# A change to a kernel

A Trainium2 kernel in Tile. Each change is traced through the code before it is run; then its result is given, and at the end why.

## The inputs

The reference program's inputs, by name, type and shape:

~~~text
x: float32 [384, 1024]
src: int32 [12672]
dst: int32 [12672]
edge_type_5: int32 [12672]
edge_type_6: int32 [12672]
L0_gnn_edge_type_weights: float32 [4]
L0_gnn_wq: float32 [1024, 1024]
L0_gnn_bq: float32 [1024]
L0_gnn_wk: float32 [1024, 1024]
L0_gnn_bk: float32 [1024]
L0_gnn_wv: float32 [1024, 1024]
L0_gnn_bv: float32 [1024]
L0_gnn_wiq: float32 [1024, 1024]
L0_gnn_biq: float32 [1024]
L0_gnn_wik: float32 [1024, 1024]
L0_gnn_bik: float32 [1024]
L0_gnn_wiv: float32 [1024, 1024]
L0_gnn_biv: float32 [1024]
L0_gnn_wo: float32 [1024, 1024]
L0_gnn_bo: float32 [1024]
L1_gnn_w_in: float32 [1024, 768]
L1_gnn_b_in: float32 [768]
L1_gnn_basis: float32 [2, 4, 768, 768]
L1_gnn_comp: float32 [2, 6, 4]
L1_gnn_root: float32 [2, 768, 768]
L1_gnn_conv_bias: float32 [2, 768]
L1_gnn_bn_gamma: float32 [2, 768]
L1_gnn_bn_beta: float32 [2, 768]
L1_gnn_w_out: float32 [768, 1024]
L1_gnn_b_out: float32 [1024]
L1_gnn_ln_gamma: float32 [1024]
L1_gnn_ln_beta: float32 [1024]
~~~

## The kernel

This version passes the check below.

~~~python
import math
from contextlib import ExitStack
import numpy as np
import concourse.bass as bass
import concourse.tile as tile
from concourse import mybir
from concourse._compat import with_exitstack
F32 = mybir.dt.float32
F16 = mybir.dt.float16
BF16 = mybir.dt.bfloat16
I32 = mybir.dt.int32
AF = mybir.ActivationFunctionType
ALU = mybir.AluOpType
P = 128
N = 384
NT = N // P
E = 12672
EC = E // P
D = 1024
KD = D // P
H = 16
HD = D // H
DC = 768
KC = DC // P
R = 6
B = 4
L = 2
LN_EPS = 1e-5
BN_EPS = 1e-5
NEG = -1e30
MT = 4
PER = 27
PAD = MT * PER
PIECES = (0, 3, 6, 9, 12, 15, 18, 21, 24, PER)
MCELLS, ACELLS = N * N, N * R * N
BQ, BK, BV, BIQ, BIK, BIV, B_IN, CB, GAM, BET, NCOL = 0, 8, 16, 24, 32, 40, 48, 54, 66, 78, 90
R_BO, R_BOUT, R_LNG, R_LNB = range(4)
@with_exitstack
def gnn_kernel(ctx: ExitStack, tc: tile.TileContext, out, x, edges, chunks, cols, rows, small,
               wq, wk, wv, wiq, wik, wiv, wo, w_in, basis, root, w_out):
    nc = tc.nc
    PSUM = bass.MemoryType.PSUM
    ctx.enter_context(tc.manual_schedule(engines={mybir.EngineType.PE, mybir.EngineType.Pool, mybir.EngineType.SP,
                                                  mybir.EngineType.DVE}))
    const = ctx.enter_context(tc.tile_pool(name="const", bufs=1))
    wpool = ctx.enter_context(tc.tile_pool(name="wpool", bufs=5))
    keep = ctx.enter_context(tc.tile_pool(name="keep", bufs=1))
    tiny = ctx.enter_context(tc.tile_pool(name="tiny", bufs=4))
    tables = ctx.enter_context(tc.tile_pool(name="tables", bufs=1, space=bass.MemoryType.DRAM))
    psum = ctx.enter_context(tc.tile_pool(name="psum", bufs=1, space=PSUM))
    ring = list(range(8))
    def bank(i, name):
        return psum.tile([P, 512], F32, tag=f"bank{i}", name=name)
    def next_bank(name, among=range(8)):
        i = next(i for i in ring if i in among)
        ring.remove(i)
        ring.append(i)
        return bank(i, name)
    def wload(src, name):
        w = wpool.tile([P, *src.shape[1:]], F32, tag="w", name=name)
        nc.sync.dma_start(w, src)
        return w
    turn = [0]
    def evacuate(dst, src, bias=None, relu=False):
        turn[0] ^= 1
        if turn[0]:
            if relu:
                nc.scalar.activation(dst, src, AF.Relu, bias=0.0 if bias is None else bias)
            elif bias is not None:
                nc.scalar.activation(dst, src, AF.Identity, bias=bias)
            else:
                nc.scalar.copy(dst, src)
        elif relu:
            if bias is None:
                nc.vector.tensor_scalar(dst, src, 0.0, None, ALU.max)
            else:
                nc.vector.tensor_scalar(dst, src, bias, 0.0, ALU.add, ALU.max)
        elif bias is not None:
            nc.vector.tensor_scalar(dst, src, bias, None, ALU.add)
        else:
            nc.vector.tensor_copy(dst, src)
    x_sb = keep.tile([P, NT, D], F32, name="x_sb")
    for t in range(NT):
        nc.sync.dma_start(x_sb[:, t, :], x[t * P:(t + 1) * P, :])
    cols_sb = const.tile([P, NCOL], F32, name="cols_sb")
    nc.scalar.dma_start(cols_sb, cols)
    small_sb = const.tile([P, 52], F32, name="small_sb")
    jp = const.tile([P, P], I32, name="jp")
    nc.gpsimd.iota(jp, pattern=[[1, P]], base=0, channel_multiplier=-1)
    ident = const.tile([P, P], F32, name="ident")
    nc.vector.tensor_scalar(ident, jp, 0.0, None, ALU.is_equal)
    ones = const.tile([P, P], F32, name="ones")
    nc.gpsimd.memset(ones, 1.0)
    hT = keep.tile([P, KD, N], F32, tag="hT", name="hT")
    mask8 = keep.tile([P, NT, N], F32, name="mask8")
    def row_sums(src):
        st = tiny.tile([P, 2, 6], F32, tag="st", name="st")
        for j in range(2):
            nc.vector.bn_stats(st[:, j, :], src(j))
        return st
    def row_spread(st):
        mv = tiny.tile([P, 2], F32, tag="mv", name="mv")
        nc.vector.bn_aggr(mv, st.rearrange("p a b -> p (a b)"))
        sd = tiny.tile([P, 1], F32, tag="sd", name="sd")
        nc.vector.tensor_scalar(sd, mv[:, 1:2], LN_EPS, None, ALU.add)
        nc.scalar.activation(sd, sd, AF.Sqrt)
        return mv, sd
    def spread_of_x(t):
        return row_spread(row_sums(lambda j: x_sb[:, t, j * 512:(j + 1) * 512]))
    def norm(t, h, mv, sd):
        nc.vector.reciprocal(sd, sd)
        nc.vector.tensor_scalar(h, x_sb[:, t, :], mv[:, 0:1], sd, ALU.subtract, ALU.mult)
    def relu_T(dst, t, h, turns=None):
        for k in range(0, KD, 4):
            ps = next_bank("ps_h")
            for j in range(4):
                nc.tensor.transpose(ps[:, j * P:(j + 1) * P], h[:, (k + j) * P:(k + j + 1) * P], ident)
            if turns is not None:
                turn[0] = turns
            evacuate(dst[:, k:k + 4, t * P:(t + 1) * P], ps.rearrange("p (k n) -> p k n", k=4), relu=True)
    mtab = [tables.tile([MCELLS + P, 1], F32, name=f"mtab{i}") for i in range(MT)]
    atab = [tables.tile([ACELLS + P, 1], F32, name=f"atab{i}") for i in range(2)]
    keys_d = tables.tile([PAD, P], I32, name="keys_d")
    def edge_steps(ep):
        nat = ep.tile([EC, 3, P], I32, name="nat")
        nc.sync.dma_start(nat, chunks)
        edges_i = ep.tile([P, 4, EC], I32, name="edges_i")
        nc.sync.dma_start(edges_i, edges)
        none = ep.tile([P, NT * N], F32, name="none")
        nc.gpsimd.memset(none, 8.0 * NEG)
        zero = ep.tile([P, NT * N], F32, name="zero")
        nc.gpsimd.memset(zero, 0.0)
        yield
        cell_n = ep.tile([EC, P], F32, name="cell_n")
        nc.vector.scalar_tensor_tensor(cell_n, nat[:, 0, :], float(N), nat[:, 1, :], ALU.mult, ALU.add)
        keys_n = ep.tile([EC, P], I32, name="keys_n")
        nc.vector.scalar_tensor_tensor(keys_n, cell_n, 8.0, nat[:, 2, :], ALU.mult, ALU.add)
        nc.gpsimd.dma_start(keys_d[:EC], keys_n)
        own = ep.tile([P, 2, PAD], F32, name="own")
        sr = ep.tile([P, EC], F32, name="sr")
        key = ep.tile([P, EC], F32, name="key")
        nc.vector.scalar_tensor_tensor(own[:, 0, :EC], edges_i[:, 0, :], float(N), edges_i[:, 1, :], ALU.mult, ALU.add)
        nc.vector.scalar_tensor_tensor(key, own[:, 0, :EC], 8.0, edges_i[:, 3, :], ALU.mult, ALU.add)
        nc.vector.scalar_tensor_tensor(sr, edges_i[:, 0, :], float(R), edges_i[:, 3, :], ALU.mult, ALU.add)
        nc.vector.scalar_tensor_tensor(own[:, 1, :EC], sr, float(N), edges_i[:, 1, :], ALU.mult, ALU.add)
        part = ep.tile([P, 1], F32, name="part")
        nc.vector.tensor_scalar(part, jp[:, 0:1], -1.0, None, ALU.mult)
        away = ep.tile([P, 2, PAD], F32, name="away")
        for i, n in ((0, MCELLS), (1, ACELLS)):
            nc.vector.tensor_scalar(away[:, i, :EC], own[:, i, :EC], part, -1.0, ALU.subtract, ALU.mult)
            nc.vector.tensor_scalar(away[:, i, :EC], away[:, i, :EC], float(n), None, ALU.add)
        later = ep.tile([P, P], F32, name="later")
        nc.vector.tensor_scalar(later, jp, 0.0, None, ALU.is_gt)
        weigh = ep.tile([P, P], F32, name="weigh")
        nc.vector.tensor_scalar(weigh, later, 1023.0, 1.0, ALU.mult, ALU.add)
        nc.sync.dma_start(small_sb, small.to_broadcast([P, 52]))
        for i in range(MT):
            nc.sync.dma_start(mtab[i][:MCELLS, :].rearrange("(p f) o -> p (f o)", p=P), none)
        sp = ep.tile([P, 3, 4], F32, name="sp")
        nc.vector.scalar_tensor_tensor(sp[:, 0, :], small_sb[:, 0:4], -1.0, small_sb[:, 0:4], ALU.mult, ALU.min)
        nc.scalar.activation(sp[:, 0, :], sp[:, 0, :], AF.Exp)
        nc.vector.tensor_scalar(sp[:, 0, :], sp[:, 0, :], 1.0, None, ALU.add)
        nc.scalar.activation(sp[:, 0, :], sp[:, 0, :], AF.Ln)
        nc.vector.scalar_tensor_tensor(sp[:, 1, :], small_sb[:, 0:4], 0.0, sp[:, 0, :], ALU.max, ALU.add)
        nc.vector.tensor_scalar(sp[:, 2, :], sp[:, 1, :], 8.0, None, ALU.mult)
        code = ep.tile([P, EC], I32, name="code")
        nc.vector.tensor_scalar(code, edges_i[:, 2, :], 3.0, None, ALU.add)
        nc.vector.tensor_scalar(code, code, 3, None, ALU.bitwise_and)
        pick = ep.tile([P, EC], F32, name="pick")
        m_val = const.tile([P, EC], F32, name="m_val")
        nc.vector.tensor_scalar(m_val, code, 0.0, sp[:, 2, 0:1], ALU.is_equal, ALU.mult)
        for k in range(1, 4):
            nc.vector.tensor_scalar(pick, code, float(k), sp[:, 2, k:k + 1], ALU.is_equal, ALU.mult)
            nc.vector.tensor_tensor(m_val, m_val, pick, ALU.add)
        count = const.tile([P, 2, PAD], F32, name="count")
        at = const.tile([P, 2, PAD], I32, name="at")
        def tables_in(r):
            return MT if r < EC - (MT - 1) * PER else MT - 1
        def find_cells(p):
            r0, r1 = PIECES[p:p + 2]
            nt = tables_in(r0)
            row = ep.tile([P, 2, MT * 3, P], I32, tag="row", name="row", bufs=3)[:, :, :nt * (r1 - r0)]
            nc.sync.dma_start(row[:, 1].rearrange("p (j c) n -> p j (c n)", j=nt),
                              keys_d.rearrange("(j c) n -> j (c n)", j=MT)[None, :nt, r0 * P:r1 * P]
                              .to_broadcast([P, nt, (r1 - r0) * P]))
            nc.vector.tensor_scalar(row[:, 0], row[:, 1], 3, None, ALU.logical_shift_right)
            def rounds(v):
                return v.rearrange("p (j c) -> p j c", j=MT)[:, :nt, r0:r1]
            def find(i, mine, times, least):
                for n in range(nt * (r1 - r0)):
                    c = n // (r1 - r0) * PER + r0 + n % (r1 - r0)
                    same = ep.tile([P, P], F32, tag="same", name="same", bufs=2)
                    nc.vector.scalar_tensor_tensor(same, row[:, i, n, :], mine[:, c:c + 1], times,
                                                   ALU.is_equal, ALU.mult, accum_out=count[:, i, c:c + 1])
                off = ep.tile([P, MT, 3], F32, tag="off", name="off", bufs=2)[:, :nt, :]
                nc.vector.scalar_tensor_tensor(off, rounds(count[:, i, :]), least, rounds(away[:, i, :]),
                                               ALU.is_ge, ALU.mult)
                nc.vector.tensor_tensor(rounds(at[:, i, :]), off, rounds(own[:, i, :]), ALU.add)
            find(0, own[:, 0, :], later, 1.0)
            return lambda: find(1, key, weigh, 1024.0)
        def put_mask(c):
            nc.gpsimd.indirect_dma_start(mtab[c // PER][:, :], bass.IndirectOffsetOnAxis(at[:, 0, c:c + 1], 0),
                                         m_val[:, c:c + 1], None)
        def put_count():
            i, c = next(counts)
            nc.gpsimd.indirect_dma_start(atab[0 if i < 9 else i % 2][:, :],
                                         bass.IndirectOffsetOnAxis(at[:, 1, c:c + 1], 0),
                                         count[:, 1, c:c + 1], None, compute_op=ALU.add)
        def clear(i, r):
            nc.sync.dma_start(atab[i][:ACELLS, :].rearrange("(r p f) o -> r p (f o)", p=P, r=R)[r], zero)
        counts = enumerate(j * PER + r for r in range(PER) for j in range(tables_in(r)))
        def put_rounds(p):
            for r in range(*PIECES[p:p + 2]):
                for j in range(tables_in(r)):
                    put_mask(j * PER + r)
                for _ in range(r // 9):
                    put_count()
        rest = [find_cells(p) for p in range(3)]
        put_rounds(0)
        put_rounds(1)
        for find_more in rest:
            find_more()
        for step in range(2, 18):
            yield
            for i in {5: (0,), 6: (1,), 7: (2, 3), 8: (4, 5)}.get(step, (step - 4,) if 10 <= step < 16 else ()):
                clear(i // R, i % R)
            if step in (6, 8, 10, 12, 14, 16):
                find_cells(step // 2)()
            for p in {3: (2,), 9: (3,), 10: (4,), 11: (5,), 16: (6, 7), 17: (8,)}.get(step, ()):
                put_rounds(p)
        yield
        for i in range(EC - 9 - 2 * 9):
            put_count()
            if i == 1:
                V = [mask8] + [ep.tile([P, NT, N], F32, name=f"V{j}") for j in range(1, MT)]
                for v, tab in zip(V, mtab):
                    nc.gpsimd.dma_start(v, tab[:MCELLS, :].rearrange("(t p d) o -> p t (d o)", p=P, t=NT))
                for v in V[1:]:
                    given = ep.tile([P, NT, N], F32, tag="given", name="given")
                    nc.vector.tensor_scalar(given, v, 4.0 * NEG, None, ALU.is_gt)
                    nc.vector.copy_predicated(mask8, given.bitcast(I32), v)
                for n in range(NT):
                    blk = mask8[:, n, n * P:(n + 1) * P]
                    bare = ep.tile([P, P], F32, tag="bare", name="bare", bufs=2)
                    nc.vector.scalar_tensor_tensor(bare, blk, 4.0 * NEG, ident, ALU.is_lt, ALU.mult)
                    nc.vector.copy_predicated(blk, bare.bitcast(I32), sp[:, 2, 3:4].to_broadcast([P, P]))
    A = None
    def mix(l, b, r, dst):
        w = small_sb[:, 4 + (l * R + r) * B + b:][:, :1]
        if r == 0:
            nc.vector.tensor_scalar(dst, A[:, r], w, None, ALU.mult)
        else:
            nc.vector.scalar_tensor_tensor(dst, A[:, r], w, dst, ALU.mult, ALU.add)
    def mix_relation(l, r, At):
        for b in range(B):
            mix(l, b, r, At[:, b])
    def relation_steps(pool, tabs):
        def add_up(r):
            s = pool.tile([P, N], F32, tag="sum", name="sum", bufs=3)
            nc.gpsimd.tensor_tensor(s, A[:, r, 0, :], A[:, r, 1, :], ALU.add)
            nc.gpsimd.tensor_tensor(s, s, A[:, r, 2, :], ALU.add)
            return s
        for r in range(R):
            nc.gpsimd.dma_start(A[:, r], tabs[1][r], accum_op=ALU.add)
        sums = [add_up(0), add_up(1)]
        for r in range(R):
            yield
            ps = next_bank("ps_cnt")
            nc.tensor.matmul(ps[:, :N], ones, sums[r], start=True, stop=True)
            rn = pool.tile([P, N], F32, tag="rn", name="rn", bufs=2)
            nc.vector.tensor_scalar(rn, ps[:, :N], 1.0, None, ALU.max)
            nc.vector.reciprocal(rn, rn)
            nc.gpsimd.tensor_tensor(A[:, r], A[:, r], rn[:, None, :].to_broadcast([P, NT, N]), ALU.mult)
            if r + 2 < R:
                sums.append(add_up(r + 2))
            if r:
                mix_relation(0, r - 1, At)
        yield
        mix_relation(0, R - 1, At)
    with ExitStack() as inner:
        ap = inner.enter_context(tc.tile_pool(name="attn", bufs=2))
        def act_tile(name):
            return ap.tile([P, KD, N], F32, tag="T", name=name, bufs=4)
        def project(w, src, bias, name):
            dst = act_tile(name)
            for part in range(4):
                wt_ = wload(w[part], f"w_{name}")
                for o in range(2):
                    oc = part * 2 + o
                    ps = next_bank(f"ps_{name}")
                    for k in range(KD):
                        nc.tensor.matmul(ps[:, :N], wt_[:, k, o * P:(o + 1) * P], src[:, k, :],
                                         start=(k == 0), stop=(k == KD - 1))
                    nc.scalar.activation(dst[:, oc, :], ps[:, :N], AF.Identity,
                                         bias=cols_sb[:, bias + oc:bias + oc + 1])
                fill(1)
            return dst
        def fill(n):
            for _ in range(n):
                if next(steps, "end") == "end":
                    break
        boB = ap.tile([P, D], F32, name="boB", bufs=1)
        with tc.tile_pool(name="edge", bufs=1, side="right") as ep:
            xn = ap.tile([P, NT, D], F32, tag="T", name="xn", bufs=4)
            with tc.manual_schedule(engines={mybir.EngineType.Activation}):
                ms = spread_of_x(0)
                for t in range(NT):
                    if t + 1 < NT:
                        st = row_sums(lambda j: x_sb[:, t + 1, j * 512:(j + 1) * 512])
                    norm(t, xn[:, t, :], *ms)
                    if t + 1 < NT:
                        ms = row_spread(st)
                    relu_T(hT, t, xn[:, t, :], 0 if t < NT - 1 else None)
            steps = edge_steps(ep)
            q = project(wq, hT, BQ, "q")
            q2 = project(wiq, q, BIQ, "q2")
            k_ = project(wk, hT, BK, "k")
            nc.sync.dma_start(boB, rows[R_BO:R_BO + 1, :].to_broadcast([P, D]))
            k2 = project(wik, k_, BIK, "k2")
            for t in range(NT):
                nc.vector.tensor_tensor(x_sb[:, t, :], x_sb[:, t, :], boB, ALU.add)
            v = project(wv, hT, BV, "v")
            v2 = ap.tile([P, NT, D], F32, tag="T", name="v2", bufs=4)
            def second_v(half, t, w):
                ps = next_bank("ps_v2", (4, 5, 6, 7))
                for k in range(KD):
                    nc.tensor.matmul(ps, v[:, k, t * P:(t + 1) * P], w[k // 4][:, k % 4, :],
                                     start=(k == 0), stop=(k == KD - 1))
                return lambda: nc.scalar.copy(v2[:, t, half * 512:(half + 1) * 512], ps)
            for half in range(2):
                w = [wload(wiv[half, j], "w_v2") for j in range(2)]
                for t in range(NT - 2 * half):
                    second_v(half, t, w)()
            fill(1000)
        ctx.enter_context(tc.manual_schedule(engines={mybir.EngineType.Activation}))
        late = ctx.enter_context(tc.tile_pool(name="late", bufs=1, side="right"))
        soft_stack = ExitStack()
        soft = soft_stack.enter_context(tc.tile_pool(name="soft", bufs=1, side="right"))
        At = late.tile([P, B, NT, N], F32, name="At")
        A = late.tile([P, R, NT, N], F32, name="A")
        prA = keep.tile([P, KD, N], F32, tag="hT", name="prA")
        prB = soft.tile([P, KD, N], F32, name="prB")
        w_o = [[wload(wo[half, j], "w_o") for j in range(2)] for half in range(2)]
        attT = act_tile("attT")
        scale = 1.0 / math.sqrt(HD)
        STEPS = (H // 2) * NT
        def pair(g):
            return g // NT, g % NT
        def probs(g):
            i = g % 8
            return (prA if i < 4 else prB)[:, 2 * (i % 4):2 * (i % 4) + 2, :]
        score = {}
        def scores(g):
            hc, t = pair(g)
            score[g] = [bank(g % 2 * 2 + j, "ps_s") for j in range(2)]
            for j in range(2):
                ho = slice(j * HD, (j + 1) * HD)
                nc.tensor.matmul(score[g][j][:, :N], q2[ho, hc, t * P:(t + 1) * P], k2[ho, hc, :],
                                 start=True, stop=True)
        total = {}
        def exponents(g):
            t = g % NT
            total[g] = tiny.tile([P, 2], F32, tag="total", name="total")
            tops = tiny.tile([P, 2], F32, tag="top", name="top")
            s = []
            for j, ps in enumerate(score.pop(g)):
                s.append(soft.tile([P, N], F32, tag="s", name="s", bufs=4))
                nc.vector.tensor_tensor_reduce(s[j], ps[:, :N], mask8[:, t, :], -scale, 3.0e38,
                                               ALU.add, ALU.min, tops[:, j:j + 1])
            for j in range(2):
                nc.scalar.activation(probs(g)[:, j, :], s[j], AF.Exp, bias=tops[:, j:j + 1], scale=-1.0,
                                     accum_out=total[g][:, j:j + 1])
        def normalise(g):
            inv = tiny.tile([P, 2], F32, tag="inv", name="inv")
            nc.vector.reciprocal(inv, total.pop(g))
            for j in range(2):
                nc.vector.tensor_scalar(probs(g)[:, j, :], probs(g)[:, j, :], inv[:, j:j + 1], None, ALU.mult)
        def turned(g):
            return At[:, g % 4, 0:2, :]
        def turn_probs(g):
            p, m = pair(g)
            for j in range(2):
                ps = next_bank("ps_pT", (4, 5, 6))
                for t in range(NT):
                    nc.tensor.transpose(ps[:, t * P:(t + 1) * P], probs(NT * p + t)[:, j, m * P:(m + 1) * P], ident)
                (nc.scalar.copy if j else nc.vector.tensor_copy)(turned(g)[:, j, :], ps[:, :N])
        pso = {}
        def gather(g):
            p, m = pair(g)
            if m == 0:
                pso[p] = bank(7, "ps_o")
            for j in range(2):
                h = 2 * p + j
                nc.tensor.matmul(pso[p][j * HD:(j + 1) * HD, :N], v2[:, m, h * HD:(h + 1) * HD], turned(g)[:, j, :],
                                 start=(m == 0), stop=(m == NT - 1))
            if m == NT - 1:
                nc.scalar.activation(attT[:, p, :], pso.pop(p)[:, :N], AF.Identity, bias=cols_sb[:, BIV + p:BIV + p + 1])
        def multiply_o(ps, t, half, ks):
            for k in ks:
                nc.tensor.matmul(ps, attT[:, k, t * P:(t + 1) * P], w_o[half][k // 4][:, k % 4, :],
                                 start=(k == 0), stop=(k == KD - 1))
        LEAD = 5
        for f in (0, 2):
            scores(f)
            scores(f + 1)
            put_v = second_v(1, f // 2 + 1, w)
            for i in (f, f + 1):
                exponents(i)
                if i:
                    normalise(i - 1)
            put_v()
        scores(4)
        scores(5)
        exponents(4)
        normalise(3)
        for g in range(STEPS + 1):
            f = g + LEAD
            if g < STEPS:
                turn_probs(g)
            if f < STEPS:
                exponents(f)
            if f - 1 in total:
                normalise(f - 1)
            if f + 1 < STEPS:
                scores(f + 1)
            if g == STEPS:
                ps_y = [next_bank("ps_y", range(7)) for _ in range(2)]
                multiply_o(ps_y[0], 0, 0, range(KD - 1))
            if g > 0:
                gather(g - 1)
            if f + 2 == STEPS:
                w_x = [act_tile("w_x") for _ in range(2)]
                for half in range(2):
                    nc.sync.dma_start(w_x[half], w_in[half])
                tabs = [tab[:ACELLS, :].rearrange("(t p r d) o -> r p t (d o)", p=P, r=R, t=NT) for tab in atab]
                w_first = [wload(basis[0, 0, part], "w_c") for part in range(3)]
                for r in range(R):
                    nc.sync.dma_start(A[:, r], tabs[0][r])
                steps = relation_steps(late, tabs)
                fill(1)
        soft_stack.close()
        xtp = ctx.enter_context(tc.tile_pool(name="xtp", bufs=2, side="right"))
        h2T = keep.tile([P, KD, N], F32, tag="hT", name="h2T")
        xn = ap.tile([P, NT, D], F32, tag="T", name="xn", bufs=4)
        for t in range(NT):
            for half in range(2):
                hs = slice(half * 512, (half + 1) * 512)
                if t:
                    ps = next_bank("ps_y")
                    multiply_o(ps, t, half, range(KD))
                else:
                    ps = ps_y[half]
                    if half == 0:
                        multiply_o(ps_y[1], 0, 1, range(KD - 1))
                    multiply_o(ps, 0, half, [KD - 1])
                nc.vector.tensor_tensor(x_sb[:, t, hs], ps, x_sb[:, t, hs], ALU.add)
            norm(t, xn[:, t, :], *spread_of_x(t))
            if t:
                relu_T(h2T, t - 1, xn[:, t - 1, :])
        relu_T(h2T, NT - 1, xn[:, NT - 1, :])
        XT = xtp.tile([P, KC, N], F32, tag="XT", name="XT")
        for oc in range(KC):
            ps = next_bank("ps_x", range(6))
            for k in range(KD):
                nc.tensor.matmul(ps[:, :N], w_x[oc // 3][:, k, oc % 3 * P:(oc % 3 + 1) * P], h2T[:, k, :],
                                 start=(k == 0), stop=(k == KD - 1))
            nc.scalar.activation(XT[:, oc, :], ps[:, :N], AF.Relu, bias=cols_sb[:, B_IN + oc:B_IN + oc + 1])
    with tc.tile_pool(name="conv", bufs=1) as cp:
        rowsB = keep.tile([P, 3, D], F32, tag="hT", name="rowsB")
        for j, r in enumerate((R_BOUT, R_LNG, R_LNB)):
            nc.scalar.dma_start(rowsB[:, j, :], rows[r:r + 1, :].to_broadcast([P, D]))
        for l in range(L):
            H_ = []
            for b in range(B):
                ps = [next_bank("ps_g") for _ in range(2 * NT)]
                for part in range(3):
                    w = w_first.pop(0) if w_first else wload(basis[l, b, part], "w_c")
                    for j in range(2):
                        k = 2 * part + j
                        for n in range(2 * NT):
                            nc.tensor.matmul(ps[n][:, :N], XT[:, k, n // 2 * P:(n // 2 + 1) * P],
                                             w[:, j, n % 2 * N:(n % 2 + 1) * N], start=(k == 0), stop=(k == KC - 1))
                    if l == 0:
                        fill(1)
                H_.append(cp.tile([P, NT, DC], F32, tag="H", name="H", bufs=4))
                for n in range(2 * NT):
                    nc.scalar.copy(H_[b][:, n // 2, n % 2 * N:(n % 2 + 1) * N], ps[n][:, :N])
                if l == 1 and b == 0:
                    for r in range(R):
                        mix_relation(1, r, At)
            w = [wload(root[l, part], "w_c") for part in range(3)]
            XN = xtp.tile([P, KC, N], F32, tag="XT", name="XN")
            for o in range(KC):
                os = slice(o * P, (o + 1) * P)
                ps = next_bank("ps_c")
                for k in range(KC):
                    nc.tensor.matmul(ps[:, :N], w[k // 2][:, k % 2, os], XT[:, k, :], start=(k == 0), stop=False)
                for b in range(B):
                    for n in range(NT):
                        nc.tensor.matmul(ps[:, :N], H_[b][:, n, os], At[:, b, n, :],
                                         start=False, stop=(b == B - 1 and n == NT - 1))
                c = l * KC + o
                u = cp.tile([P, N], F32, tag="u", name="u", bufs=3)
                nc.scalar.activation(u, ps[:, :N], AF.Relu, bias=cols_sb[:, CB + c:CB + c + 1])
                nc.vector.tensor_tensor(XN[:, o, :], u, XT[:, o, :], ALU.add)
                st = tiny.tile([P, 6], F32, tag="stb", name="stb")
                nc.vector.bn_stats(st, XN[:, o, :])
                mv = tiny.tile([P, 2], F32, tag="mvb", name="mvb")
                nc.vector.bn_aggr(mv, st)
                sc = tiny.tile([P, 3], F32, tag="sc", name="sc")
                nc.vector.tensor_scalar(sc[:, 0:1], mv[:, 1:2], BN_EPS, None, ALU.add)
                nc.scalar.activation(sc[:, 0:1], sc[:, 0:1], AF.Sqrt)
                nc.vector.reciprocal(sc[:, 0:1], sc[:, 0:1])
                nc.vector.tensor_tensor(sc[:, 1:2], sc[:, 0:1], cols_sb[:, GAM + c:GAM + c + 1], ALU.mult)
                nc.vector.tensor_tensor(sc[:, 2:3], mv[:, 0:1], sc[:, 1:2], ALU.mult)
                nc.vector.tensor_tensor(sc[:, 2:3], cols_sb[:, BET + c:BET + c + 1], sc[:, 2:3], ALU.subtract)
                nc.vector.tensor_scalar(XN[:, o, :], XN[:, o, :], sc[:, 1:2], sc[:, 2:3], ALU.mult, ALU.add)
            XT = XN
        for t in range(NT):
            nc.gpsimd.tensor_tensor(x_sb[:, t, :], x_sb[:, t, :], rowsB[:, 2, :], ALU.add)
        w = [wload(w_out[part], "w_out") for part in range(3)]
        for t in range(NT):
            hf = cp.tile([P, NT * DC], F32, tag="H", name="hf", bufs=4)[:, :D]
            ps = [next_bank("ps_f") for _ in range(2)]
            for ks in ((range(4), range(4, KC)) if t == 0 else (range(KC),)):
                for half in range(2):
                    for k in ks:
                        nc.tensor.matmul(ps[half], XT[:, k, t * P:(t + 1) * P],
                                         w[k // 2][:, k % 2, half * 512:(half + 1) * 512],
                                         start=(k == 0), stop=(k == KC - 1))
            def half_of(j):
                hs = slice(j * 512, (j + 1) * 512)
                nc.vector.tensor_tensor(hf[:, hs], ps[j], rowsB[:, 0, hs], ALU.add)
                return hf[:, hs]
            mv, sd = row_spread(row_sums(half_of))
            parts = ((nc.sync, slice(0, 512)), (nc.scalar, slice(512, D)))
            for _, cs in parts:
                nc.vector.scalar_tensor_tensor(hf[:, cs], hf[:, cs], mv[:, 0:1], rowsB[:, 1, cs], ALU.subtract, ALU.mult)
            nc.vector.reciprocal(sd, sd)
            for queue, cs in parts:
                nc.vector.scalar_tensor_tensor(hf[:, cs], hf[:, cs], sd, x_sb[:, t, cs], ALU.mult, ALU.add)
                queue.dma_start(out[t * P:(t + 1) * P, cs], hf[:, cs])
def _by_outputs(w, n):
    *lead, i, o = w.shape
    w = w.reshape(*lead, i // P, P, n, o // n)
    m = len(lead)
    return w.transpose(*range(m), m + 2, m + 1, m, m + 3)
def _by_rows(w, n):
    *lead, i, o = w.shape
    w = w.reshape(*lead, n, i // P // n, P, o)
    m = len(lead)
    return w.transpose(*range(m), m, m + 2, m + 1, m + 3)
def _by_inputs(w):
    i, o = w.shape
    return w.reshape(2, i // P // 2, P, 2, o // 2).transpose(3, 0, 2, 1, 4)
def _column(v):
    return v.reshape(-1, P).T
def kernel(**inputs):
    import concourse.bacc as bacc
    from concourse.bass_utils import run_bass_kernel_spmd
    a = {k: np.asarray(v) for k, v in inputs.items()}
    g0, g1 = (lambda k: a["L0_gnn_" + k]), (lambda k: a["L1_gnn_" + k])
    chunks = np.stack([a[k].reshape(EC, P) for k in ("src", "dst", "edge_type_6")], axis=1)
    edges = np.stack([a[k].reshape(EC, P).T for k in ("src", "dst", "edge_type_5", "edge_type_6")], axis=1)
    cols = [g0("bq"), g0("bk"), g0("bv"), g0("biq"), g0("bik"), g0("biv"), g1("b_in"), g1("conv_bias"), g1("bn_gamma"),
            g1("bn_beta")]
    rows = [g0("bo"), g1("b_out"), g1("ln_gamma"), g1("ln_beta")]
    small = np.concatenate([g0("edge_type_weights"), g1("comp").reshape(-1)])
    arrays = {
        "x": a["x"],
        "edges": edges,
        "chunks": chunks,
        "cols": np.concatenate([_column(c) for c in cols], axis=1),
        "rows": np.stack(rows),
        "small": small[None],
        **{k: _by_outputs(g0(k).T, 4) for k in ("wq", "wk", "wv", "wiq", "wik")},
        **{k: _by_inputs(g0(k).T) for k in ("wiv", "wo")},
        "w_in": _by_outputs(g1("w_in"), 2),
        **{k: _by_rows(g1(k), 3) for k in ("basis", "root", "w_out")},
    }
    arrays = {f"in_{k}": np.ascontiguousarray(v) for k, v in arrays.items()}
    nc = bacc.Bacc("TRN2", target_bir_lowering=False, num_devices=1)
    args = [nc.dram_tensor(k, v.shape, mybir.dt.from_np(v.dtype), kind="ExternalInput").ap()
            for k, v in arrays.items()]
    out = nc.dram_tensor("out", (N, D), F32, kind="ExternalOutput").ap()
    with tile.TileContext(nc) as tc:
        gnn_kernel(tc, out, *args)
    return run_bass_kernel_spmd(nc, [arrays], core_ids=[0]).results[0]["out"]
~~~

## The check

Each version is built for the chip and then run in the instruction-level simulator with its race detector on. The run must end, and the outputs must be finite and agree with the reference within bounds. A version can fail by a data race, a semaphore race, a deadlock, NaN or inf, wrong values, a read of memory that it has not written, or a refusal by the build. The simulator fills memory that was never written with NaN and refuses most reads of bytes that still belong to an earlier tile. Tile gives a tile its slot at its first write; tiles of one tag take their slots in the order in which the code first writes them, while other ready work may be reordered; a deadlock over slots is found when the kernel is built. The race detector takes semaphore waits and drains, with what follows from them, as order. Queue order serves between TensorE's matmuls and transposes, except in the row-tile case below; on another engine it does not order a compute instruction's write after an earlier compute instruction's read, whatever the distance. It also counts as data races, when nothing orders them, two engines on one PSUM bank and 32-partition quadrant, reads included; two matmuls from different row tiles of one tiling mode into one bank and quadrant; and two Pool instructions in which different Q7 cores both read or both write the same 16 partitions, the cores being counted from each operand's start partition. A wait on an engine's compute instruction covers its earlier compute instructions. Most reads of SBUF or PSUM bytes last written under another tensor's name are refused, padding included.

## Change 1, to the kernel above

~~~diff
--- before.py
+++ after.py
@@ -22,6 +22,7 @@
 HD = D // H
 DC = 768
 KC = DC // P
+HC = DC // 2
 R = 6
 B = 4
 L = 2
@@ -92,7 +93,7 @@
     ones = const.tile([P, P], F32, name="ones")
     nc.gpsimd.memset(ones, 1.0)
     hT = keep.tile([P, KD, N], F32, tag="hT", name="hT")
-    mask8 = keep.tile([P, NT, N], F32, name="mask8")
+    mask8 = keep.tile([P, NT, N], F32, tag="mask8", name="mask8")
     def row_sums(src):
         st = tiny.tile([P, 2, 6], F32, tag="st", name="st")
         for j in range(2):
@@ -245,38 +246,30 @@
                     nc.vector.scalar_tensor_tensor(bare, blk, 4.0 * NEG, ident, ALU.is_lt, ALU.mult)
                     nc.vector.copy_predicated(blk, bare.bitcast(I32), sp[:, 2, 3:4].to_broadcast([P, P]))
     A = None
-    def mix(l, b, r, dst):
-        w = small_sb[:, 4 + (l * R + r) * B + b:][:, :1]
-        if r == 0:
-            nc.vector.tensor_scalar(dst, A[:, r], w, None, ALU.mult)
-        else:
-            nc.vector.scalar_tensor_tensor(dst, A[:, r], w, dst, ALU.mult, ALU.add)
-    def mix_relation(l, r, At):
-        for b in range(B):
-            mix(l, b, r, At[:, b])
-    def relation_steps(pool, tabs):
-        def add_up(r):
-            s = pool.tile([P, N], F32, tag="sum", name="sum", bufs=3)
-            nc.gpsimd.tensor_tensor(s, A[:, r, 0, :], A[:, r, 1, :], ALU.add)
-            nc.gpsimd.tensor_tensor(s, s, A[:, r, 2, :], ALU.add)
-            return s
-        for r in range(R):
-            nc.gpsimd.dma_start(A[:, r], tabs[1][r], accum_op=ALU.add)
-        sums = [add_up(0), add_up(1)]
-        for r in range(R):
-            yield
-            ps = next_bank("ps_cnt")
-            nc.tensor.matmul(ps[:, :N], ones, sums[r], start=True, stop=True)
-            rn = pool.tile([P, N], F32, tag="rn", name="rn", bufs=2)
-            nc.vector.tensor_scalar(rn, ps[:, :N], 1.0, None, ALU.max)
-            nc.vector.reciprocal(rn, rn)
-            nc.gpsimd.tensor_tensor(A[:, r], A[:, r], rn[:, None, :].to_broadcast([P, NT, N]), ALU.mult)
-            if r + 2 < R:
-                sums.append(add_up(r + 2))
-            if r:
-                mix_relation(0, r - 1, At)
-        yield
-        mix_relation(0, R - 1, At)
+    def mix(l, r, At, bs=range(B)):
+        for b in bs:
+            w = small_sb[:, 4 + (l * R + r) * B + b:][:, :1]
+            if r == 0:
+                nc.scalar.activation(At[:, b], A[:, r], AF.Identity, scale=w)
+            else:
+                nc.vector.scalar_tensor_tensor(At[:, b], A[:, r], w, At[:, b], ALU.mult, ALU.add)
+    sums = {}
+    def add_up(r):
+        sums[r] = late.tile([P, N], F32, tag="sum", name="sum", bufs=2)
+        nc.gpsimd.tensor_tensor(sums[r], A[:, r, 0, :], A[:, r, 1, :], ALU.add)
+        nc.gpsimd.tensor_tensor(sums[r], sums[r], A[:, r, 2, :], ALU.add)
+    def add_tables(tab, *rs):
+        for r in rs:
+            nc.gpsimd.dma_start(A[:, r], tab[r], accum_op=ALU.add)
+    def share(r):
+        ps = next_bank("ps_cnt", ring[1:])
+        nc.tensor.matmul(ps[:, :N], ones, sums[r], start=True, stop=True)
+        rn = late.tile([P, N], F32, tag="rn", name="rn", bufs=2)
+        nc.vector.tensor_scalar(rn, ps[:, :N], 1.0, None, ALU.max)
+        nc.vector.reciprocal(rn, rn)
+        nc.gpsimd.tensor_tensor(A[:, r], A[:, r], rn[:, None, :].to_broadcast([P, NT, N]), ALU.mult)
+        if r + 2 < R:
+            add_up(r + 2)
     with ExitStack() as inner:
         ap = inner.enter_context(tc.tile_pool(name="attn", bufs=2))
         def act_tile(name):
@@ -337,7 +330,7 @@
         soft_stack = ExitStack()
         soft = soft_stack.enter_context(tc.tile_pool(name="soft", bufs=1, side="right"))
         At = late.tile([P, B, NT, N], F32, name="At")
-        A = late.tile([P, R, NT, N], F32, name="A")
+        A = late.tile([P, R, NT, N], F32, tag="A", name="A")
         prA = keep.tile([P, KD, N], F32, tag="hT", name="prA")
         prB = soft.tile([P, KD, N], F32, name="prB")
         w_o = [[wload(wo[half, j], "w_o") for j in range(2)] for half in range(2)]
@@ -434,10 +427,13 @@
                     nc.sync.dma_start(w_x[half], w_in[half])
                 tabs = [tab[:ACELLS, :].rearrange("(t p r d) o -> r p t (d o)", p=P, r=R, t=NT) for tab in atab]
                 w_first = [wload(basis[0, 0, part], "w_c") for part in range(3)]
+                w_first += [wload(basis[0, 1, part], "w_c") for part in range(2)]
                 for r in range(R):
                     nc.sync.dma_start(A[:, r], tabs[0][r])
-                steps = relation_steps(late, tabs)
-                fill(1)
+                add_tables(tabs[1], 0, 1, 2)
+                add_up(0)
+                add_up(1)
+                add_tables(tabs[1], 3, 4, 5)
         soft_stack.close()
         xtp = ctx.enter_context(tc.tile_pool(name="xtp", bufs=2, side="right"))
         h2T = keep.tile([P, KD, N], F32, tag="hT", name="h2T")
@@ -466,42 +462,110 @@
                                  start=(k == 0), stop=(k == KD - 1))
             nc.scalar.activation(XT[:, oc, :], ps[:, :N], AF.Relu, bias=cols_sb[:, B_IN + oc:B_IN + oc + 1])
     with tc.tile_pool(name="conv", bufs=1) as cp:
-        rowsB = keep.tile([P, 3, D], F32, tag="hT", name="rowsB")
-        for j, r in enumerate((R_BOUT, R_LNG, R_LNB)):
-            nc.scalar.dma_start(rowsB[:, j, :], rows[r:r + 1, :].to_broadcast([P, D]))
+        def block(X, n, i):
+            return X.rearrange("p (c i) n -> p i c n", i=2)[:, i, :, n * P:(n + 1) * P]
+        def node_sums(X):
+            S = cp.tile([P, 4, 3, P], F32, tag="S", name="S")
+            for i, a, b, op in ((0, block(X, 1, 0), block(X, 1, 1), ALU.add), (1, S[:, 0], block(X, 0, 0), ALU.subtract),
+                                (2, block(X, 0, 0), block(X, 1, 0), ALU.subtract),
+                                (3, block(X, 0, 1), S[:, 1], ALU.subtract)):
+                nc.vector.tensor_tensor(S[:, i], a, b, op)
+            return S
+        def weight_sums(w):
+            T13 = keep.tile([P, 3, 2, HC], F32, tag="hT", name="T13")
+            T2 = keep.tile([P, 3, HC], F32, tag="mask8", name="T2")
+            T4 = cp.tile([P, 3, HC], F32, tag="T4", name="T4")
+            for c in range(3):
+                nc.vector.tensor_tensor(T13[:, c], w[c][:, :, HC:], w[c][:, 0, :].rearrange("p (o d) -> p o d", o=2),
+                                        ALU.subtract)
+                nc.vector.tensor_tensor(T2[:, c], w[c][:, 1, HC:], T13[:, c, 0], ALU.subtract)
+                nc.vector.tensor_tensor(T4[:, c], w[c][:, 1, :HC], T2[:, c], ALU.subtract)
+            return T13[:, :, 0], T2, T13[:, :, 1], T4
+        w_first = [w_first[:3], w_first[3:]]
+        def load_basis(l, b):
+            w = w_first.pop(0) if w_first else []
+            return w + [wload(basis[l, b, part], "w_c") for part in range(len(w), 3)]
+        def shares(*rs):
+            return lambda: [share(r) for r in rs]
+        def mixes(l, r, *bs):
+            return lambda: mix(l, r, At, bs)
+        between = {(0, 0, 2): shares(0), (0, 0, 4): shares(1), (0, 1, 0): lambda: (mix(0, 0, At), share(2)),
+                   (0, 1, 1): mixes(0, 1, 0, 1), (0, 1, 2): mixes(0, 1, 2, 3),
+                   (0, 2, 0): shares(3), (0, 2, 1): mixes(0, 2, 0, 1), (0, 2, 2): mixes(0, 2, 2, 3),
+                   (0, 3, 0): shares(4), (0, 3, 1): mixes(0, 3, 0, 1), (0, 3, 2): mixes(0, 3, 2, 3),
+                   (0, 3, 4): shares(5), (0, 4, 0): mixes(0, 4, 0, 1), (0, 4, 1): mixes(0, 4, 2, 3),
+                   (0, 4, 2): mixes(0, 5, 0, 1), (0, 4, 3): mixes(0, 5, 2, 3),
+                   (1, 0, 0): mixes(1, 0, 0, 1, 2, 3)}
+        for i in range(10):
+            between[1, (i + 1) // 3, (i + 1) % 3] = mixes(1, 1 + i // 2, *((0, 1), (2, 3))[i % 2])
+        def go_between(*site):
+            between.pop(site, lambda: None)()
+        S = node_sums(XT)
+        w = load_basis(0, 0)
+        T = weight_sums(w)
         for l in range(L):
             H_ = []
+            rest = None
             for b in range(B):
-                ps = [next_bank("ps_g") for _ in range(2 * NT)]
-                for part in range(3):
-                    w = w_first.pop(0) if w_first else wload(basis[l, b, part], "w_c")
-                    for j in range(2):
-                        k = 2 * part + j
-                        for n in range(2 * NT):
-                            nc.tensor.matmul(ps[n][:, :N], XT[:, k, n // 2 * P:(n // 2 + 1) * P],
-                                             w[:, j, n % 2 * N:(n % 2 + 1) * N], start=(k == 0), stop=(k == KC - 1))
-                    if l == 0:
-                        fill(1)
                 H_.append(cp.tile([P, NT, DC], F32, tag="H", name="H", bufs=4))
-                for n in range(2 * NT):
-                    nc.scalar.copy(H_[b][:, n // 2, n % 2 * N:(n % 2 + 1) * N], ps[n][:, :N])
-                if l == 1 and b == 0:
-                    for r in range(R):
-                        mix_relation(1, r, At)
+                hs = [[H_[b][:, n, i * HC:(i + 1) * HC] for i in range(2)] for n in range(NT)]
+                pe, pf, pb, pc, pa = [next_bank("ps_g")[:, :N] for _ in range(5)]
+                def times(ps, x, y, start=False):
+                    for c in range(3):
+                        nc.tensor.matmul(ps, x[:, c], y[:, c], start=start and c == 0, stop=(c == 2))
+                for c in range(3):
+                    for ps, n, i, o, first in ((pa, 0, 0, 0, True), (pe, 2, 0, 0, True), (pf, 2, 0, 1, True),
+                                               (pb, 0, 1, 0, True), (pe, 2, 1, 0, False), (pf, 2, 1, 1, False)):
+                        nc.tensor.matmul(ps, block(XT, n, i)[:, c], w[c][:, i, o * HC:(o + 1) * HC],
+                                         start=(first and c == 0), stop=(c == 2))
+                    if c == 0 and rest:
+                        rest()
+                    go_between(l, b, c)
+                nc.scalar.copy(hs[0][0], pa)
+                nc.vector.tensor_tensor(hs[0][0], hs[0][0], pb, ALU.add)
+                times(pc, S[:, 0], T[0], True)
+                nc.scalar.copy(hs[2][0], pe)
+                nc.scalar.copy(hs[2][1], pf)
+                nc.scalar.copy(hs[1][1], pc)
+                times(pa, S[:, 1], T[1])
+                nc.scalar.copy(hs[0][1], pa)
+                for c in range(3):
+                    nc.tensor.matmul(pc, S[:, 3, c], w[c][:, 1, HC:], start=False, stop=(c == 2))
+                nc.vector.tensor_tensor(hs[0][1], hs[0][1], pc, ALU.add)
+                times(pa, S[:, 2], T[2])
+                nc.vector.tensor_tensor(hs[1][1], hs[1][1], pa, ALU.add)
+                def rest(pa=pa, X=XT, T4=T[3], dst=hs[1][0]):
+                    times(pa, block(X, 1, 1), T4)
+                    nc.scalar.copy(dst, pa)
+                if b + 1 < B:
+                    w = load_basis(l, b + 1)
+                    T = weight_sums(w)
+                go_between(l, b, 4)
             w = [wload(root[l, part], "w_c") for part in range(3)]
             XN = xtp.tile([P, KC, N], F32, tag="XT", name="XN")
+            pr = [next_bank("ps_c")[:, :N] for _ in range(KC)]
+            for k in range(KC):
+                for o in range(KC):
+                    nc.tensor.matmul(pr[o], w[k // 2][:, k % 2, o * P:(o + 1) * P], XT[:, k, :], start=(k == 0), stop=False)
+                if k == 0:
+                    rest()
+                go_between(l, B, k)
+            if l + 1 < L:
+                w = load_basis(l + 1, 0)
+            else:
+                rowsB = late.tile([P, 3, D], F32, tag="A", name="rowsB")
+                for j, r in enumerate((R_BOUT, R_LNG, R_LNB)):
+                    nc.scalar.dma_start(rowsB[:, j, :], rows[r:r + 1, :].to_broadcast([P, D]))
             for o in range(KC):
                 os = slice(o * P, (o + 1) * P)
-                ps = next_bank("ps_c")
-                for k in range(KC):
-                    nc.tensor.matmul(ps[:, :N], w[k // 2][:, k % 2, os], XT[:, k, :], start=(k == 0), stop=False)
+                ps = pr[o]
                 for b in range(B):
                     for n in range(NT):
-                        nc.tensor.matmul(ps[:, :N], H_[b][:, n, os], At[:, b, n, :],
+                        nc.tensor.matmul(ps, H_[b][:, n, os], At[:, b, n, :],
                                          start=False, stop=(b == B - 1 and n == NT - 1))
                 c = l * KC + o
-                u = cp.tile([P, N], F32, tag="u", name="u", bufs=3)
-                nc.scalar.activation(u, ps[:, :N], AF.Relu, bias=cols_sb[:, CB + c:CB + c + 1])
+                u = cp.tile([P, N], F32, tag="u", name="u", bufs=2)
+                nc.scalar.activation(u, ps, AF.Relu, bias=cols_sb[:, CB + c:CB + c + 1])
                 nc.vector.tensor_tensor(XN[:, o, :], u, XT[:, o, :], ALU.add)
                 st = tiny.tile([P, 6], F32, tag="stb", name="stb")
                 nc.vector.bn_stats(st, XN[:, o, :])
@@ -515,7 +579,11 @@
                 nc.vector.tensor_tensor(sc[:, 2:3], mv[:, 0:1], sc[:, 1:2], ALU.mult)
                 nc.vector.tensor_tensor(sc[:, 2:3], cols_sb[:, BET + c:BET + c + 1], sc[:, 2:3], ALU.subtract)
                 nc.vector.tensor_scalar(XN[:, o, :], XN[:, o, :], sc[:, 1:2], sc[:, 2:3], ALU.mult, ALU.add)
+                if o == 2 and l + 1 < L:
+                    T = weight_sums(w)
             XT = XN
+            if l + 1 < L:
+                S = node_sums(XT)
         for t in range(NT):
             nc.gpsimd.tensor_tensor(x_sb[:, t, :], x_sb[:, t, :], rowsB[:, 2, :], ALU.add)
         w = [wload(w_out[part], "w_out") for part in range(3)]
~~~

### Trace

1. Hunks.
- `HC = 384`.
- `mask8` gets tag "mask8" (`keep`, one slot), later shared with `T2`.
- `relation_steps` becomes `mix`, `add_up`, `add_tables`, `share`; "sum" goes from 3 to 2 slots; the r=0 mix moves to ScalarE.
- `A` gets tag "A", shared with `rowsB`.
- Two more "w" loads enter the attention tail; `add_up(0)`, `add_up(1)` run there.
- The convolution becomes a Winograd product with `S`, `T13` (tag "hT"), `T2`, `T4`, five banks per basis, deferred `rest()`; six root banks at once; `u` gets 2 slots.

2. Algebra. With A11=`block(X,0,0)`, A12=`block(X,0,1)`, A21=`block(X,1,0)`, A22=`block(X,1,1)`: S0=A21+A22, S1=S0−A11, S2=A11−A21, S3=A12−S1. With Bio=`w[c][:, i, o*HC:]`: T[0]=B12−B11, T[2]=B22−B21 or B22−B12? `w[c][:, :, HC:]` is (B12,B22), minus `w[c][:,0,:]` split as (B11,B12): B22−B12. T[1]=B22−T[0]; T4=B21−T[1].
- `hs[0][0]`=A11B11+A12B21, correct.
- `pa`+=S1·T[1] gives U2; `hs[0][1]`=U2+S0·T[0]+S3·B22, the Winograd C12.
- `pa`+=S2·T[2] gives U3; `hs[1][1]`=S0·T[0]+U3, C22.
- `rest`: U3+A22(B21−T[1]), C21.
Row chunk k=2c+i agrees between `block` and `_by_rows`. Each continued group relies on written-bits; the Trainium skill page "PSUM — Partial Sum Buffer" states that on hardware the last-matmul flag clears nothing and that hardware allows a synchronised mid-group read. Each bank gets one `start=True`. The values hold.

3. "w" slots, five. `w_o` holds four; five `w_first` loads follow, so four wait for `multiply_o` to end. Behind them on the sync queue stand the `A` loads, whose consumers are Pool instructions; `multiply_o` needs neither, and `w_x` is issued before. In the convolution: b=0 uses three slots, basis 1 parts 0,1 hold two; part 2 waits for `w[0]` of b=0, last read by `S[:, 3, c]` against `w[c][:, 1, HC:]`, issued earlier. Later loads likewise follow every reader of their slot in program order. At the layer end `load_basis(l+1, 0)` follows all root matmuls. No cycle.

4. Single-slot T tiles. `weight_sums` for b+1 writes `T4` on VectorE while the old `T4` is still to be read by `rest()`, which is issued later, after c=0 of b+1. Do those c=0 matmuls need anything behind the stalled write? They need `w[0]`, `XT` and free banks. Between the stalled `T4` write and `rest` VectorE holds the remaining weight sums and `go_between(l, b, 4)`: `shares(1)` at (0,0,4), `shares(5)` at (0,3,4). At (0,3,4) no `weight_sums` precedes. At (0,0,4) the matmul of `share(1)` precedes `rest` on TensorE and needs `sums[1]` (Pool, done) and a free bank.

5. Banks, ring written by age. Take the ring before b=0 as r0..r7. pe,pf,pb,pc,pa = r0..r4; ring: r5,r6,r7,r0..r4. `share(0)` at (0,0,2) picks from `ring[1:]`: r6; ring r5,r7,r0,r1,r2,r3,r4,r6. Its VectorE readers precede `weight_sums`. `share(1)` takes r7, free; ring r5,r0,r1,r2,r3,r4,r6,r7.
b=1: pe=r5, pf=r0, pb=r1, pc=r2, pa=r3. Old `pa` r4 is spared. r0, r1 were emptied by ScalarE copies; r3 (old `pc`) by a VectorE add before `weight_sums`. So c=0 runs, `rest` runs, `T4` is released. Ring r4,r6,r7,r5,r0,r1,r2,r3. `share(2)` at (0,1,0) takes r6; ring r4,r7,r5,r0,r1,r2,r3,r6.
b=2: r4,r7,r5,r0,r1; old `pa` r3 spared. Ring r2,r3,r6,r4,r7,r5,r0,r1. `share(3)` at (0,2,0) takes r3, after `rest()` has written and copied it; ring r2,r6,r4,r7,r5,r0,r1,r3.
b=3: r2,r6,r4,r7,r5; old `pa` r1 spared. Ring r0,r1,r3,r2,r6,r4,r7,r5. `share(4)` takes r1 after `rest`; ring r0,r3,r2,r6,r4,r7,r5,r1. `share(5)` takes r3; ring r0,r2,r6,r4,r7,r5,r1,r3.

6. Root banks, layer 0. `pr` takes six: r0,r2,r6,r4,r7,r5. r5 is `pa` of b=3, whose `rest()` is still pending. The k=0 trip writes `pr[5]` with `start=(k == 0)` before `if k == 0: rest()`. `pr[5]` needs the only slot of that bank's tag (`psum` has `bufs=1`). The slot is released after all accesses of the old `pa`, including `times(pa, block(X, 1, 1), T4)` in `rest`. TensorE is in `tc.manual_schedule(engines={...PE...})`, so that matmul stands behind the `pr[5]` matmul. Each waits on the other.

7. Recount, since step 6 decides. After each five-bank draw `pa` is last in the ring (position 8). Basis 0: two shares follow, `pa` falls to position 6, the draw takes 1–5, spared. Basis 1: one share, position 7. Basis 2: one share, position 7. Basis 3: `between` has `(0, 3, 0): shares(4)` and `(0, 3, 4): shares(5)`, both taking position 2, so `pa` falls to position 6, and `range(KC)` draws positions 1–6. The collision stands. `ring[1:]` is a copy evaluated before the call, so each share takes the second entry as counted; the start order of the ring does not matter. Layer 1 has no shares: `pa` stays at position 8 and six draws miss it.

8. Could the builder reorder past it? The manual schedule for PE is entered on `ctx` at the top and covers the whole kernel. The lines implementing it are left out; the printed code gives program order on TensorE. Even with free order, the race is absent: either a slot cycle or a legal order.

9. Remaining places.
- "sum": `add_up(r+2)` reuses the slot of `sums[r]`, read by the matmul just before it in `share(r)`; closed. "rn" readers precede the next writer.
- Mix order: relation r is mixed after `share(r)` at every site; (0,4,2) follows `shares(5)`. Layer 1 sites run from (1,0,0) to (1,3,1), r=0..5, both halves, none overwritten: i=0 gives (1,0,1).
- `At[:, b]` first mix overwrites by `activation(..., scale=w)`, a pointer scale, legal.
- `T13` takes "hT" after the `h2T` readers; `T2` takes "mask8" after `exponents`.
- `rowsB` takes tag "A" after the last layer-1 mix; written before its reads.
- VectorE adds read one PSUM input each.
- Space per partition in the convolution: const about 4 KiB, "w" 8 KiB×5=40, keep 12+12+4.5=28.5, late 18+27+3+3=51, xtp 18, conv S 6, T4 4.5, H 36, u 3 = 49.5; about 191 KiB plus `tiny`, under 208.

10. Weighing. Algebra, space and weight slots hold. The one fault found is in step 6: `pr[5]` draws the bank still held by the last `pa` of layer 0, and the matmul that would finish that tile stands behind it on TensorE in fixed order. This follows from the ring count on every schedule and should be reported as a slot deadlock when the kernel is built.

Verdict before the run: it deadlocks (chance of passing: 6 in 100).

### Result

The version deadlocked.

~~~text
DeadlockException: Deadlock detected!
Tile ps_c_3126 (needed by I-3132, InstMatmult from kernel.py::549) is waiting for a slot of tag 'bank1' of pool 'psum' (bufs=1); all of that tag's slots are held by ps_g_3055.
Tile w_c_3179 (needed by I-3180, InstDMACopy from kernel.py::62) is waiting for a slot of tag 'w' of pool 'wpool' (bufs=5); all of that tag's slots are held by w_c_3114, w_c_3116, w_c_3118, w_c_3175, w_c_3177.
If the tiles on a line above must be live at the same time, raise bufs= for their tag or give some of them another tag.
  line 654, in kernel: with tile.TileContext(nc) as tc:
~~~

## Why change 1 failed

Another version passed the same check. Against the failing version (the hunks that bear on the fault; one other is left out):

~~~diff
--- before.py
+++ after.py
@@ -505,37 +508,39 @@
         T = weight_sums(w)
         for l in range(L):
             H_ = []
-            rest = None
+            rest = lambda: None
             for b in range(B):
                 H_.append(cp.tile([P, NT, DC], F32, tag="H", name="H", bufs=4))
                 hs = [[H_[b][:, n, i * HC:(i + 1) * HC] for i in range(2)] for n in range(NT)]
                 pe, pf, pb, pc, pa = [next_bank("ps_g")[:, :N] for _ in range(5)]
+                kept = ring[-1]
                 def times(ps, x, y, start=False):
                     for c in range(3):
-                        nc.tensor.matmul(ps, x[:, c], y[:, c], start=start and c == 0, stop=(c == 2))
+                        nc.tensor.matmul(ps, x[:, c], y(c), start=start and c == 0, stop=(c == 2),
+                                         skip_group_check=not start)
                 for c in range(3):
                     for ps, n, i, o, first in ((pa, 0, 0, 0, True), (pe, 2, 0, 0, True), (pf, 2, 0, 1, True),
                                                (pb, 0, 1, 0, True), (pe, 2, 1, 0, False), (pf, 2, 1, 1, False)):
                         nc.tensor.matmul(ps, block(XT, n, i)[:, c], w[c][:, i, o * HC:(o + 1) * HC],
-                                         start=(first and c == 0), stop=(c == 2))
-                    if c == 0 and rest:
+                                         start=(first and c == 0), stop=(c == 2 and (i == 1 or ps is pa)))
+                    if c == 0:
                         rest()
+                        T4 = last_sums(w, T[1])
                     go_between(l, b, c)
                 nc.scalar.copy(hs[0][0], pa)
                 nc.vector.tensor_tensor(hs[0][0], hs[0][0], pb, ALU.add)
-                times(pc, S[:, 0], T[0], True)
+                times(pc, S[:, 0], lambda c: T[0][:, c], True)
                 nc.scalar.copy(hs[2][0], pe)
                 nc.scalar.copy(hs[2][1], pf)
                 nc.scalar.copy(hs[1][1], pc)
-                times(pa, S[:, 1], T[1])
+                times(pa, S[:, 1], lambda c: T[1][:, c])
                 nc.scalar.copy(hs[0][1], pa)
-                for c in range(3):
-                    nc.tensor.matmul(pc, S[:, 3, c], w[c][:, 1, HC:], start=False, stop=(c == 2))
+                times(pc, S[:, 3], lambda c: w[c][:, 1, HC:])
                 nc.vector.tensor_tensor(hs[0][1], hs[0][1], pc, ALU.add)
-                times(pa, S[:, 2], T[2])
+                times(pa, S[:, 2], lambda c: T[2][:, c])
                 nc.vector.tensor_tensor(hs[1][1], hs[1][1], pa, ALU.add)
-                def rest(pa=pa, X=XT, T4=T[3], dst=hs[1][0]):
-                    times(pa, block(X, 1, 1), T4)
+                def rest(pa=pa, X=XT, T4=T4, dst=hs[1][0]):
+                    times(pa, block(X, 1, 1), lambda c: T4[:, c])
                     nc.scalar.copy(dst, pa)
                 if b + 1 < B:
                     w = load_basis(l, b + 1)
@@ -543,7 +548,7 @@
                 go_between(l, b, 4)
             w = [wload(root[l, part], "w_c") for part in range(3)]
             XN = xtp.tile([P, KC, N], F32, tag="XT", name="XN")
-            pr = [next_bank("ps_c")[:, :N] for _ in range(KC)]
+            pr = [next_bank("ps_c", [i for i in range(8) if i != kept])[:, :N] for _ in range(KC)]
             for k in range(KC):
                 for o in range(KC):
                     nc.tensor.matmul(pr[o], w[k // 2][:, k % 2, o * P:(o + 1) * P], XT[:, k, :], start=(k == 0), stop=False)
~~~

The deadlock is over a PSUM slot at the end of layer 0. Each bank tag of pool `psum` has `bufs=1`. After the five-bank draw for the last basis, `pa` stands at position 8 of `ring`. `(0, 3, 0): shares(4)` and `(0, 3, 4): shares(5)` each take position 2 through `next_bank("ps_cnt", ring[1:])` and move that bank to the end, so `pa` falls to position 6. `pr = [next_bank("ps_c")[:, :N] for _ in range(KC)]` draws positions 1 to 6, so `pr[5]` has the tag of `pa`.

The deciding rule comes from the code. The k=0 trip writes `pr[5]` before `if k == 0: rest()`, PE is under `tc.manual_schedule`, and `rest()` still accumulates into `pa`. The matmul into `pr[5]` waits for the slot, and the slot is released only after matmuls queued behind it. The message shows a `ps_c` tile waiting on 'bank1', held by a `ps_g` tile. Line 549 is the root matmul into `pr[o]`. Counting every draw from the start gives the ring 7,6,4,5,0,1,2,3 before the first basis, so r5 of the trace is bank 1: these are `pr[5]` and that `pa`. The wait on tag 'w' likely follows: all three root parts are read by the stuck matmul or behind it, so the third load of `load_basis(l + 1, 0)` finds no free slot.

The earlier kernel copied every `ps_g` bank out before drawing `ps_c`. The repair records `kept = ring[-1]` and draws `pr` from banks with `i != kept`. This removes the cycle. The passing version also moves `T4` into `last_sums`, changes the `stop` flags and adds `skip_group_check`, so the run does not show that `kept` alone is enough to pass the check.

On a chip. The build stops while the instructions are being ordered, so no program exists and nothing reaches a chip.

The trace in hindsight. Step 6 decided it, and the recount in step 7 holds: two shares move `pa` from position 8 to 6, inside the six draws. Step 8 rested on the left-out lines of `tc.manual_schedule`; the result settles that the root matmul is not moved behind `rest()`.

The space figures of step 9 recount as written: 4+40+28.5+51+18+49.5 gives 191. 

Step 2's claim that values hold was not run for this version, and the run does not show that the bank collision is the one fault.

To carry over. When a change defers the last matmuls of a single-slot PSUM tile past later bank draws on a manually ordered TensorE, count every draw from the ring in between, helpers such as `share` included. Check that none selects the bank still held before the deferred work is issued.
